# Grouped graph network, gated recurrence, graph aggregation, then top-two expert mixture

A Trainium2 kernel in raw Bass, and a series of changes to it. Each change is traced through the code, then its result is given.

The kernel first runs a grouped graph network over 25 nodes, then a gated recurrence of 256 steps in 32 groups of 8, then a second graph aggregation and a mixture of experts over batch pairs. In the recurrence the tensor engine accumulates an input term, a bias and the recurrent terms of three gates in `g_bank[k]` and `io_bank[k]`, which alternate by group parity `k`. The scalar engine applies Sigmoid and Tanh, and the vector engine updates the cell by a scan into `PB[7]` and produces the new state. Between steps, `fill` on the vector engine and matching pieces on the other engines normalise inputs, build `x2s` and `ys`, and scale and transpose the adjacency into `adjT`. Every engine has its own instruction stream, and counting semaphores such as `h1_ready`, `tanh_ready`, `a_scaled` and `aT_ps` order accesses to shared buffers and PSUM banks.

## The inputs

The reference program's inputs, by name, type and shape:

~~~text
x: float32 [32, 256, 128]
adj: float32 [32, 256, 256]
L0_gnn_W1: float32 [5, 128, 256]
L0_gnn_b1: float32 [5, 256]
L0_gnn_W2: float32 [5, 256, 128]
L0_gnn_b2: float32 [5, 128]
L0_gnn_fusion_w: float32 [5]
L0_ffn_U_i: float32 [128, 128]
L0_ffn_V_i: float32 [128, 128]
L0_ffn_b_i: float32 [128]
L0_ffn_U_f: float32 [128, 128]
L0_ffn_V_f: float32 [128, 128]
L0_ffn_b_f: float32 [128]
L0_ffn_U_c: float32 [128, 128]
L0_ffn_V_c: float32 [128, 128]
L0_ffn_b_c: float32 [128]
L0_ffn_U_o: float32 [128, 128]
L0_ffn_V_o: float32 [128, 128]
L0_ffn_b_o: float32 [128]
L1_gnn_W: float32 [128, 128]
L1_gnn_b: float32 [128]
L1_gnn_alpha: float32 [1]
L1_ffn_gamma: float32 [128]
L1_ffn_beta: float32 [128]
L1_ffn_Wr: float32 [128, 8]
L1_ffn_br: float32 [8]
L1_ffn_W1: float32 [8, 128, 256]
L1_ffn_b1: float32 [8, 256]
L1_ffn_W2: float32 [8, 256, 128]
L1_ffn_b2: float32 [8, 128]
~~~

## The kernel

This version passes the check below. Parts that the changes do not touch are left out, as marked.

~~~python
from contextlib import ExitStack
import concourse.bass as bass
from concourse import mybir
F32 = mybir.dt.float32
F32R = mybir.dt.float32r
BF16 = mybir.dt.bfloat16
F16 = mybir.dt.float16
U32 = mybir.dt.uint32
ALU = mybir.AluOpType
ACT = mybir.ActivationFunctionType
AXX = mybir.AxisListType.X
P = 128
B, T, D = 32, 256, 128
HID = 256
E = 8
GROUPS = [list(range(25)), [0, 1, 2, 3, 4, 5, 6, 7, 8], [0, 9, 10, 11, 12, 13, 14],
          [6, 7, 8, 12, 13, 14], [3, 4, 5, 9, 10, 11]]
NG = len(GROUPS)
NN = 25
OFF = [sum(len(g) for g in GROUPS[:i]) for i in range(NG + 1)]
NP = OFF[-1]
NTILE = -(-NN * B // P)
TT = P // B
STEPS = 8
NGRP = T // STEPS
XPAD = 2
NX = XPAD + T // TT + 4
LN_EPS = 1e-5
SC = 1024.0
LAG = 3
NB2 = B // 2
C_ID = 0
C_SEL = C_ID + P
C_M5 = C_SEL + NP
C_MASK = C_M5 + NG
C_IOTA = C_MASK + 2 * NP
C_ONES = C_IOTA + E
C_SELE = C_ONES + P
C_N = C_SELE + E * P
def runs(nodes):
    out = []
    for j, n in enumerate(nodes):
        if out and out[-1][1] + out[-1][2] == n:
            out[-1][2] += 1
        else:
            out.append([j, n, 1])
    return [tuple(r) for r in out]
RUNS = [(g, j, n, k) for g in range(NG) for j, n, k in runs(GROUPS[g])]
HCHUNKS = [(0, 0, 16), (0, 16, 32)] + [(g, 0, 32) for g in range(1, NG)]
def build(nc, io):
    x_in, adj_in, out = io["x"], io["adj"], io["out"]
    with ExitStack() as ctx:
        def sb(name, shape, dt=F32, where=None):
            return (where or ctx).enter_context(nc.sbuf_tensor(name, shape, dt))
        def psum(name, shape, dt=F32, where=None):
            return (where or ctx).enter_context(nc.psum_tensor(name, shape, dt))
        def sem(name):
            return ctx.enter_context(nc.semaphore(name))
        ln_nodes_d = nc.dram_tensor("ln_nodes_d", (NTILE * P, D), F32, kind="Internal").ap()
        x2_d = nc.dram_tensor("x2_d", ((NGRP + 1) * STEPS * B, D), F32, kind="Internal").ap()
        y_d = nc.dram_tensor("y_d", ((NGRP + 1) * STEPS * B, D), F32, kind="Internal").ap()
# ... lines 62 to 71 left out
        NV = 2 * NG + NG + 2 + 2 * E
# ... lines 73 to 87 left out
        with ExitStack() as rec:
            X = sb("X", [P, NX, D], where=rec)
# ... lines 90 to 94 left out
            S = sb("S", [P, 2, B, 2], where=rec)
            GC = sb("GC", [P, B, 2], where=rec)
# ... lines 97 to 109 left out
            V = sb("V", [P, 3, P], where=pre)
            U = sb("U", [P, 3, P], where=pre)
# ... lines 112 to 126 left out
            def carve(parts, *shape):
                n = 1
                for k in shape:
                    n *= k
                a = arena[0:parts, used[0]:used[0] + n]
                used[0] += n
                names = "abc"[:len(shape)]
                return a.rearrange(f"p ({' '.join(names)}) -> p {' '.join(names)}", **dict(zip(names[1:], shape[1:])))
            XA = carve(NN, B, D)
# ... lines 136 to 138 left out
            Z = carve(P, B, NP)
# ... lines 140 to 145 left out
            R = St[0:NN]
            O = Z
# ... lines 148 to 153 left out
        def pair(name, shape, dt=F32):
            return [sb(f"{name}{i}", shape, dt) for i in range(2)]
# ... lines 156 to 177 left out
        PB = [psum(f"pb{i}", [P, 512]) for i in range(8)]
# ... lines 179 to 210 left out
        g_bank, io_bank = [PB[0], PB[1]], [PB[2], PB[3]]
        io_v = [p[:].rearrange("p (q n) -> p q n", q=2) for p in io_bank]
        def bc(ap, shape):
            return ap.to_broadcast(shape)
        def scan_flat(t):
            return t.rearrange("p b k -> p (b k)")
        nodes = lambda a: a[STEPS * B:, :].rearrange("(c m b) d -> m c (b d)", c=2, b=B)
        y_nodes, x2_nodes = nodes(y_d), nodes(x2_d)
        out_v = out.rearrange("b (c n) d -> n b c d", c=2)
        def iterations(eng, body):
            body(0, 0, 0)
            with eng.Fori(0, NB2 // 2 - 1) as it:
                body(it * 2 + 1, 1, it)
                body(it * 2 + 2, 0, it + 1)
            body(NB2 - 1, 1, NB2 // 2 - 1)
        CC = PB[7][:, 0:2 * B].rearrange("p (b k) -> p b k", k=2)
        block = ctx.enter_context(nc.Block())
        @block.sync
        def _(sp):
            for s in range(TT):
                sp.dma_start(X[s * B:(s + 1) * B, XPAD:XPAD + NTILE, :], x_tok[s, :, 0:NTILE, :]).then_inc(ld_x, 16)
            sp.dma_start(adj25[:], adj_in[:, 0:NN, 0:NN].rearrange("b n m -> n b m")).then_inc(ld_adj25, 16)
            sp.dma_start(const[:], io["consts"]).then_inc(ld_const, 16)
            sp.wait_ge(ln_nodes_ready, 1)
            sp.dma_start(ln_nodes_d.rearrange("(n p) d -> p n d", p=P), lnx[:]).then_inc(ln_nodes_stored, 16)
            sp.wait_ge(ln_nodes_stored, 16)
            sp.dma_start(XA, ln_nodes_d[0:NN * B, :].rearrange("(t b) d -> t b d", b=B)).then_inc(XA_loaded, 16)
            sp.dma_start(aW1[:], io["L0_gnn_W1"].rearrange("g d h -> d g h")).then_inc(ld_wa, 16)
            sp.dma_start(aW2[:], io["L0_gnn_W2"].rearrange("g (c h) d -> h g c d", c=2)).then_inc(ld_wa, 16)
            for s in range(TT):
                sp.dma_start(X[s * B:(s + 1) * B, XPAD + NTILE:XPAD + T // TT, :], x_tok[s, :, NTILE:, :]).then_inc(ld_x, 16)
            for i in range(2):
                sp.dma_start(adjn[i][:], adj_v[:, i]).then_inc(adj_loaded[i], 16)
            def group(G, k, more):
                sp.wait_ge(x2_ready, G + 1)
                sp.dma_start(x2_v[:, bass.ds(G * 2, 2), :], x2s[:]).then_inc(x2_stored, 16)
                sp.wait_ge(y_ready, G + 1)
                sp.dma_start(y_v[:, bass.ds(G * 2, 2), :], ys[:]).then_inc(y_stored, 16)
                if more:
                    sp.wait_ge(a_scaled, G + 1)
                    sp.dma_start(adjn[k][:], adj_v[:, bass.ds(G + 2, 1)].rearrange("n o c m -> n (o c) m")).then_inc(adj_loaded[k], 16)
            with sp.Fori(0, NGRP // 2 - 1) as it:
                for k in range(2):
                    group(it * 2 + k, k, True)
            for k in range(2):
                group(NGRP - 2 + k, k, False)
            group(NGRP, 0, False)
            sp.wait_ge(x2_stored, 16 * (NGRP + 1) + 1)
            sp.wait_ge(y_stored, 16 * (NGRP + 1) + 1)
            def load(f, par):
                sp.dma_start(yr[par][:], y_nodes[:, :, bass.ds(f * (2 * D), 2 * D)]).then_inc(cd_loaded[par], 16)
                sp.dma_start(x2r[par][:], x2_nodes[:, :, bass.ds(f * (2 * D), 2 * D)]).then_inc(cd_loaded[par], 16)
            def store(o, par):
                sp.wait_ge(out_ready, o + 1)
                sp.dma_start(out_v[:, bass.ds(o * 2, 2)], outb[par][:]).then_inc(out_stored[par], 16)
            def iteration(j, par, h):
                if not (isinstance(j, int) and j == NB2 - 1):
                    if not isinstance(j, int) or j + 2 < NB2:
                        sp.wait_ge(ht_ps, j + 1)
                        sp.wait_ge(x3_ready, j + 1)
                        load(j + 2, par)
                if not isinstance(j, int) or j > 0:
                    store(j - 1, 1 - par)
            sp.wait_ge(adjT_ready, 2 * NGRP)
            for f in range(2):
                load(f, f)
            iteration(0, 0, 0)
            with sp.Fori(0, NB2 // 2 - 2) as it:
                iteration(it * 2 + 1, 1, it)
                iteration(it * 2 + 2, 0, it + 1)
# ... lines 281 to 284 left out
            for par in range(2):
                sp.wait_ge(out_stored[par], 16 * NB2 // 2 + 1)
        @block.gpsimd
        def _(pool):
            count = [0]
            def link(ins):
                count[0] += 1
                ins.then_inc(pool_chain, 1)
                pool.wait_ge(pool_chain, count[0])
# ... lines 294 to 310 left out
            tp.memset(h2[:], 0.0).then_inc(h2_ready, 1)
            tp.memset(x2s[:, 0, 0:1], 0.0).then_inc(x2_stored, 1)
            tp.memset(ys[:, 0, 0:1], 0.0).then_inc(y_stored, 1)
            tp.memset(X[:, 0:XPAD, :], 0.0).then_inc(state_ready, 1)
            tp.memset(X[:, XPAD + T // TT:, :], 0.0).then_inc(state_ready, 1)
# ... lines 316 to 338 left out
            link(tp.tensor_copy(ones3[:, P:2 * P], ones[0:3, :]))
            tp.tensor_copy(identb[:], ident).then_inc(setup_ready, 1)
            pool.wait_ge(ld_wb, 16 * len(experts))
            link(tp.tensor_copy(b2p[:, 0, :], b2st[:]))
# ... lines 343 to 352 left out
            def y_power(G):
                pool.wait_ge(y_aggr, G + 1)
                pw(ve_y[:], mv_y[:, :, 1], eps2[:], ALU.add).then_inc(y_vareps, 1)
                pool.wait_ge(y_vareps, G + 1)
                pw(rs_y[:], ve_y[:], mhalf[:], ALU.pow).then_inc(y_rstd, 1)
            with pool.Fori(0, NGRP // 2) as it:
                for k in range(2):
                    G = it * 2 + k
                    pool.wait_ge(degs_ready, G + 1)
                    pw(dinv[:], degs[:], mhalf[:], ALU.pow)
                    pw(sdiag[:], degs[:], bc(alpha[:, 0:1], [P, 2]), ALU.mult).then_inc(dinv_ready, 1)
                    y_power(G)
                    pool.wait_ge(x_aggr, G + 1)
# ... lines 366 to 375 left out
            def m_power(f):
                pool.wait_ge(m_aggr, f + 1)
                pw(ve_m[:], mv_m[:, :, 1], eps4[:], ALU.add).then_inc(m_vareps, 1)
                pool.wait_ge(m_vareps, f + 1)
                pw(rs_m[:], ve_m[:], half4[:], ALU.pow).then_inc(m_rstd, 1)
            def keep_x3(f, par, fh):
                pool.wait_ge(out_stored[par], fh * 16 + 1)
                pw(outb[par][:], x3[par][:], bc(ones[:, 0:1].unsqueeze(2).unsqueeze(3), [P, 2, 2, D]), ALU.mult).then_inc(x3_copied, 1)
# ... lines 384 to 391 left out
        def _(pe):
# ... lines 393 to 401 left out
            for c in range(4):
                mm(PB[2 + c][:, 0:8 * NP], ones[0:NN, :], scan_flat(Dg[:, 8 * c:8 * c + 8, :]), start=True, stop=True).then_inc(dbc_ps, 1)
            pe.wait_ge(ld_small, 16 * 10)
            tr(PB[6][:, 0:P], gw[:], ident)
            tr(PB[6][:, P:P + NV], vrows[:], ident[0:NV, 0:NV]).then_inc(gwT_ps, 1)
            pe.wait_ge(Apk_ready, len(RUNS))
            for c in range(2):
# ... lines 409 to 427 left out
            for i in range(2 * len(HCHUNKS)):
# ... lines 429 to 431 left out
                n = len(GROUPS[g])
                mm(hb[i % 4][:, 0:(b1 - b0) * n], aW1[:, g, (i % 2) * P:(i % 2 + 1) * P], Z[:, b0:b1, OFF[g]:OFF[g + 1]], start=True, stop=True).then_inc(h_ps, 1)
            for i, (g, b0, b1) in enumerate(HCHUNKS):
                pe.wait_ge(h_act, i + 1)
# ... lines 436 to 439 left out
                for c in range(2):
                    m = mm(PB[2 + i % 2][:, 0:(b1 - b0) * n], aW2[:, g, c, :], Hh[:, c, b0:b1, OFF[g]:OFF[g + 1]], start=(c == 0), stop=(c == 1))
                m.then_inc(s_ps, 1)
            pe.wait_ge(s_ready, len(HCHUNKS))
            for c in range(4):
                for i in range(4):
                    q = 4 * c + i
                    m = tr(hb[c][0:2 * NP, i * P:(i + 1) * P], scan_flat(St[:, 2 * q:2 * q + 2, :]), ident)
                m.then_inc(sp_ps, 1)
            pe.wait_ge(bd_ready, 2)
            for c in range(4):
                pe.wait_ge(sp_ready, c + 1)
                bank = (PB[2], PB[3], PB[6], PB[7])[c]
                for i in range(4):
                    q = 4 * c + i
                    m = mm(bank[:, i * 2 * NP:(i + 1) * 2 * NP], Sp[:, q, :], scan_flat(Bd[:, q, :, :]), start=(i == 0), stop=True, skip_group_check=True)
                m.then_inc(z2_ps, 1)
            pe.wait_ge(fused_ready, 1)
            for i in range(NTILE):
                m = tr(PB[4 + i // 4][:, (i % 4) * P:(i % 4 + 1) * P], fused[:, i * TT:(i + 1) * TT, :].rearrange("p t b -> p (t b)"), ident)
                if i in (3, NTILE - 1):
                    m.then_inc(f_ps, 1)
            def x_transpose():
                for i in range(2):
                    m = tr(PB[4][:, i * P:(i + 1) * P], xn[:, i, :], ident)
                m.then_inc(xT_ps, 1)
            def x_gate(k, q):
                o = g_bank[k][:, 0:STEPS * B] if q == 2 else io_v[k][:, q, :]
                mm(o, us[:, q, :], xbuf[:], start=(q != 1), stop=False, skip_group_check=True)
            def biases(k):
                for q in range(3):
                    o = g_bank[k][:, 0:STEPS * B] if q == 2 else io_v[k][:, q, :]
                    mm(o, brow[:, q, :], ones3[:], start=False, stop=False, skip_group_check=True)
            pe.wait_ge(x1_ready, 2)
            pe.wait_ge(xn_ready, 1)
            x_transpose()
            pe.wait_ge(setup_ready, 1)
            pe.wait_ge(xbuf_ready, 1)
            for q in (0, 1, 2):
                x_gate(0, q)
            biases(0)
            pe.wait_ge(state_ready, 3)
            with pe.Fori(0, NGRP // 4) as it:
                for q4 in range(4):
                    G, k = it * 4 + q4, q4 % 2
                    for s in range(STEPS):
                        t = it * (4 * STEPS) + (q4 * STEPS + s)
                        cols = slice(s * B, (s + 1) * B)
                        def gate(q, p, h):
                            o = g_bank[k][:, cols] if q == 2 else io_v[k][:, q, cols]
                            return mm(o, vp[p][:, q, :], h[:], start=False, stop=True, skip_group_check=True)
                        pe.wait_ge(h1_ready, t + 1)
                        for q in (0, 1, 2):
# ... lines 493 to 501 left out
                        m.then_inc(g_ps, 1)
                        if s == 0:
                            for i in range(2):
                                m = tr(PB[5][:, i * P:(i + 1) * P], hs[1 - k][:, i * P:(i + 1) * P], ident)
                            m.then_inc(hT_ps, 1)
                        if s == 1:
                            pe.wait_ge(xn_ready, G + 2)
                            x_transpose()
                        if s in (3, 4, 5):
                            if s == 3:
                                pe.wait_ge(xbuf_ready, G + 2)
                            x_gate(1 - k, s - 3)
                        if s == 7:
                            biases(1 - k)
                        if s == 6:
                            pe.wait_ge(a_scaled, G + 1)
                            for c in range(2):
                                for n in range(2):
                                    m = tr(PB[6][:, c * T + n * P:c * T + (n + 1) * P], adjs[:, n, c * P:(c + 1) * P], ident)
                            m.then_inc(aT_ps, 1)
            pe.wait_ge(h2_ready, T + 1)
            for i in range(2):
                m = tr(PB[5][:, i * P:(i + 1) * P], hs[1][:, i * P:(i + 1) * P], ident)
            m.then_inc(hT_ps, 1)
            H = [[PB[0], PB[1]], [PB[2], PB[3]]]
            yT_b, wbc_b, fa, fb = PB[4], PB[5], PB[6], PB[7]
            def aggregate(f, par, fh):
                pe.wait_ge(cd_loaded[par], fh * 32 + 32)
                for bb in range(2):
                    for c in range(2):
                        m = mm(fa[:, bb * T:(bb + 1) * T], yr[par][:, c, bb * D:(bb + 1) * D],
                               adjT[:, bass.ds(f * 2 + bb, 1), c, :].rearrange("p o n -> p (o n)"),
                               start=(bb == 0 and c == 0), stop=(c == 1), skip_group_check=True)
                m.then_inc(ht_ps, 1)
            def project(f):
                for i in range(4):
                    mm(fb[:, i * P:(i + 1) * P], ones3[:, 0:P], brow[:, 3, :], start=(i == 0), stop=False, skip_group_check=True)
                pe.wait_ge(hts_ready, f + 1)
                for i in range(4):
                    m = mm(fb[:, i * P:(i + 1) * P], hts[:, i * P:(i + 1) * P], gnn_wT[:], start=False, stop=True, skip_group_check=True)
                m.then_inc(c_ps, 1)
            def normed_transpose(f):
                pe.wait_ge(xh_ready, f + 1)
                for i in range(4):
                    m = tr(fa[:, i * P:(i + 1) * P], xh[:, i, :], ident)
                m.then_inc(xhT_ps, 1)
            def logits(f):
                pe.wait_ge(xnT_ready, f + 1)
                for i in range(4):
                    m = mm(fb[:, i * E:(i + 1) * E], xnT[:, i * P:(i + 1) * P], wr[:], start=(i == 0), stop=True, skip_group_check=True)
                m.then_inc(logits_ps, 1)
            def weights_transpose(f):
                pe.wait_ge(wp_ready, f + 1)
                for i in range(4):
                    m = mm(fb[0:3 * E, i * P:(i + 1) * P], wp[:, i, :, :].rearrange("p k e -> p (k e)"), identb[:], start=(i == 0), stop=True, skip_group_check=True)
                m.then_inc(wT_ps, 1)
            def layer1(n, e, par):
                if n is not None:
                    pe.wait_ge(gelu_ready, n)
                for c in range(2):
                    for k, (w, x) in enumerate(((w1hi, xhi), (w1lo, xhi), (w1hi, xlo))):
                        m = mm(H[e % 2][c][:], w[:, e, c * P:(c + 1) * P], x[par][:], start=(k == 0), stop=(k == 2))
                m.then_inc(l1_ps, 1)
            def weight_rows(n, e, par):
                if n is not None:
                    pe.wait_ge(gw_ready, n)
                mm(wbc_b[:], sel_e[:, e, :], wT[par][:], start=True, stop=True).then_inc(wbc_ps, 1)
            def layer2(n, e, par):
                if e == 0:
                    for i in range(3):
                        mm(yT_b[:], b2p[:, i, :], wT[par][:], start=(i == 0), stop=False, skip_group_check=True)
                pe.wait_ge(glo_ready, n + 1)
                k = 0
                for c in range(2):
                    for w, g in ((w2hi, ghi), (w2lo, ghi), (w2hi, glo)):
                        k += 1
                        m = mm(yT_b[:], w[:, e, c, :], g[e % 4][:, c, :], start=False, stop=(e == E - 1 and k == 6), skip_group_check=True)
                m.then_inc(l2_ps, 1)
            def out_transpose(o):
                pe.wait_ge(yT_ready, o + 1)
                for i in range(4):
                    m = tr(fb[:, i * P:(i + 1) * P], yTs[:, i * P:(i + 1) * P], ident)
                m.then_inc(yo_ps, 1)
            pe.wait_ge(adjT_ready, 2 * NGRP)
            pe.wait_ge(x2_ready, NGRP + 1)
            aggregate(0, 0, 0)
# ... lines 588 to 630 left out
        def _(act):
# ... lines 632 to 650 left out
            act.wait_ge(dgs_ready, 1)
            av(dgr[:], dgs[:], ACT.Sqrt).then_inc(dgr_ready, 1)
            act.wait_ge(exp_in, 1)
            av(fe[:], fw[:], ACT.Exp, bias=fmax[:, 0:1], accum_out=fs[:]).then_inc(exp_out, 1)
            for c in range(4):
                act.wait_ge(dbc_ps, c + 1)
                av(scan_flat(Dbc[:, 8 * c:8 * c + 8, :]), PB[2 + c][:, 0:8 * NP], ACT.Copy).then_inc(dbc_sb, 1)
            act.wait_ge(gwT_ps, 1)
            av(gnn_wT[:], PB[6][:, 0:P], ACT.Copy)
            av(vcols[:], PB[6][:, P:P + NV], ACT.Copy).then_inc(gwT_sb, 1)
            act.wait_ge(gwT_sb, 1)
            act.wait_ge(ld_wb, 16 * 6)
            av(w1hi[:], wst[:].rearrange("p (e h) -> p e h", e=E), ACT.Copy).then_inc(whi_ready, 1)
            av(w2hi[:], w2st[:], ACT.Copy).then_inc(whi_ready, 1)
            hb = [PB[4], PB[5], PB[0], PB[1]]
            for i in range(0, 2 * len(HCHUNKS), 2):
                g, b0, b1 = HCHUNKS[i // 2]
                n = len(GROUPS[g])
                act.wait_ge(h_ps, i + 1)
                av(Hh[:, 0, b0:b1, OFF[g]:OFF[g + 1]], hb[i % 4][:, 0:(b1 - b0) * n].rearrange("p (b n) -> p b n", n=n),
                   ACT.Relu, bias=ab1[:, g, 0:1]).then_inc(h_act, 1)
            for c in range(4):
                act.wait_ge(sp_ps, c + 1)
                av(Sp[:, 4 * c:4 * c + 4, :].rearrange("p q d -> p (q d)"), hb[c][0:2 * NP, :], ACT.Copy).then_inc(sp_ready, 1)
            act.wait_ge(z2_ready, 4)
            act.wait_ge(gate_ready, 1)
            for g in range(NG):
                n = len(GROUPS[g])
                dst = fused[:, 0:NN, :].rearrange("p t b -> p b t") if g == 0 else O[:, :, OFF[g]:OFF[g + 1]]
                av(dst, Z2[:, :, OFF[g]:OFF[g + 1]], ACT.Relu, scale=gwt[:, g:g + 1], bias=gb2[:, g:g + 1]).then_inc(relu_ready, 1)
            def x_evacuate():
                return av(xbuf[:], PB[4][:, 0:STEPS * B], ACT.Copy)
            act.wait_ge(xT_ps, 1)
            x_evacuate().then_inc(xbuf_ready, 1)
            act.wait_ge(state_ready, 3)
            act.wait_ge(split_ready, 1)
            with act.Fori(0, NGRP // 4) as it:
                for q4 in range(4):
                    G, k = it * 4 + q4, q4 % 2
                    for s in range(STEPS):
                        t = it * (4 * STEPS) + (q4 * STEPS + s)
                        cols = slice(s * B, (s + 1) * B)
                        act.wait_ge(io_ps, t + 1)
                        av(S[:, :, :, 1], io_v[k][:, :, cols], ACT.Sigmoid, scale=1 / SC)
                        act.wait_ge(g_ps, t + 1)
                        av(GC[:, :, 0], g_bank[k][:, cols], ACT.Tanh, scale=1 / SC).then_inc(gates_ready, 1)
                        act.wait_ge(cell_ready, t + 1)
                        av(tanh_c[:], CC[:, :, 1], ACT.Tanh).then_inc(tanh_ready, 1)
                        if s == 0:
                            act.wait_ge(adj_loaded[k], it * 32 + (q4 // 2 * 16 + 16))
                            av(junk[:], adjn[k][:, 0, :], ACT.Copy, accum_out=deg[:, 0:1])
                        if s == 2:
                            act.wait_ge(xT_ps, G + 2)
                            x_evacuate().then_inc(xbuf_ready, 1)
                        if s == 1:
                            av(junk[:], adjn[k][:, 1, :], ACT.Copy, accum_out=deg[:, 1:2]).then_inc(deg_ready, 1)
                        if s in (6, 7):
                            c = s - 6
                            act.wait_ge(aT_ps, G + 1)
                            av(junk[:, 0:1], ident[:, 0:1], ACT.Copy)
                            av(adjT[:, bass.ds(G, 1), c, :].rearrange("p o n -> p (o n)"), PB[6][:, c * T:(c + 1) * T], ACT.Copy,
                               scale=dinv[:, c:c + 1]).then_inc(adjT_ready, 1)
            def aggregate_evacuate(f):
                act.wait_ge(ht_ps, f + 1)
                av(hts[:], PB[6][:], ACT.Copy).then_inc(hts_ready, 1)
            def scaled_evacuate(f, par):
                act.wait_ge(xhT_ps, f + 1)
                av(xnT[:], PB[6][:], ACT.Identity, scale=gamma, bias=beta).then_inc(xnT_ready, 1)
                av(xhi[par][:], PB[6][:], ACT.Identity, scale=gamma, bias=beta).then_inc(xhi_ready, 1)
            def router_tanh(f):
                act.wait_ge(dif_ready, f + 1)
                av(th[:], dif[:], ACT.Tanh, scale=0.5).then_inc(th_ready, 1)
            def weights_evacuate(f, par):
                act.wait_ge(wT_ps, f + 1)
                av(wT[par][:], PB[7][0:3 * E, :], ACT.Copy).then_inc(wT_ready, 1)
            def upper_half(n, e, ring=True):
                if ring:
                    act.wait_ge(l2_ps, n - 3)
                act.wait_ge(gw_ready, n + 1)
                av(ghi[e % 4][:], Gw[e % 2][:], ACT.Copy).then_inc(ghi_ready, 1)
            def y_evacuate(o):
                act.wait_ge(l2_ps, o * E + E)
                av(yTs[:], PB[4][:], ACT.Copy).then_inc(yT_ready, 1)
            aggregate_evacuate(0)
            scaled_evacuate(0, 0)
            router_tanh(0)
            weights_evacuate(0, 0)
            def iteration(j, par, h):
                first, last = (isinstance(j, int) and j == q for q in (0, NB2 - 1))
                f, fpar = j + 1, 1 - par
                for e in range(E):
# ... lines 742 to 745 left out
                    for c in range(2):
                        a = av(Gl[e % 2][:, c, :], PB[2 * (e % 2) + c][:], ACT.Gelu, bias=eb1[:, e, c:c + 1])
                    a.then_inc(gelu_ready, 1)
                    if not (first and e < 1):
# ... lines 750 to 763 left out
        def _(dve):
            v = nc.vector
            count = [0]
            def link(ins):
                count[0] += 1
                ins.then_inc(chain, 1)
                dve.wait_ge(chain, count[0])
# ... lines 771 to 811 left out
            link(v.tensor_reduce(fmax[:], fw[:], AXX, ALU.max))
            v.tensor_scalar(fmax[:], fmax[:], -1.0, None, ALU.mult).then_inc(exp_in, 1)
            for c in range(2):
                dve.wait_ge(bp_ps, c + 1)
# ... lines 816 to 842 left out
            link(v.reciprocal(fr[:], fs[:]))
            link(v.tensor_scalar(gwt[:], fe[:], fr[:, 0:1], None, ALU.mult))
            v.tensor_tensor(gb2[:], gwt[:], ab2, ALU.mult).then_inc(gate_ready, 1)
            v.tensor_scalar(alpha[:], alpha[:], 1e-10, None, ALU.max)
            for c in range(4):
                dve.wait_ge(z2_ps, c + 1)
# ... lines 849 to 861 left out
            for G in range(2):
                dve.wait_ge(x1_ready, 1)
                for i in range(2):
                    ins = v.bn_stats(st_x[:, i, :], X[:, XPAD + 2 * G + i, :])
                link(ins)
                for i in range(2):
                    ins = v.bn_aggr(mv_x[:, i, :], st_x[:, i, :])
                ins.then_inc(var_first, 1)
                dve.wait_ge((rstd_first, x_rstd)[G], 1)
                if G == 0:
                    for i in range(2):
                        ins = v.tensor_scalar(xn[:, i, :], X[:, XPAD + i, :], mv_x[:, i, 0:1], rs_x[:, i:i + 1], ALU.subtract, ALU.mult)
                    ins.then_inc(xn_ready, 1)
                    dve.wait_ge(xn_ready, 1)
            dve.wait_ge(x1_ready, 2)
            dve.wait_ge(ld_x, 32 * TT)
            dve.wait_ge(state_ready, 3)
            dve.wait_ge(tiny_ready, 3)
            dve.wait_ge(xT_ps, 1)
            def y_norm(G):
                for i in range(2):
                    ins = v.tensor_scalar(ys[:, i, :], x2s[:, i, :], mv_y[:, i, 0:1], rs_y[:, i:i + 1], ALU.subtract, ALU.mult)
                ins.then_inc(y_ready, 1)
            def h_scaled_add(G, i):
                return v.scalar_tensor_tensor(out=x2s[:, i, :], in0=PB[5][:, i * P:(i + 1) * P], scalar=1 / SC,
                                              in1=X[:, bass.ds(G * 2 + i, 1), :].rearrange("p o d -> p (o d)"), op0=ALU.mult, op1=ALU.add)
            def fill(G, k, s, it):
                def x_tile(i):
                    return X[:, bass.ds(G * 2 + (4 + i), 1), :].rearrange("p o d -> p (o d)")
                if s == 0:
                    dve.wait_ge(x_rstd, G + 1)
                    for i in range(2):
                        ins = v.tensor_scalar(xn[:, i, :], x_tile(i), mv_x[:, i, 0:1], rs_x[:, i:i + 1], ALU.subtract, ALU.mult)
                    ins.then_inc(xn_ready, 1)
                if s == 1:
                    dve.wait_ge(hT_ps, G + 1)
                    dve.wait_ge(x2_stored, G * 16 + 1)
                    h_scaled_add(G, 0)
                    h_scaled_add(G, 1).then_inc(x2_ready, 1)
                if s == 2:
                    dve.wait_ge(deg_ready, G + 1)
                    v.scalar_tensor_tensor(out=degs[:], in0=deg[:], scalar=0.0, in1=deg[:], op0=ALU.is_equal, op1=ALU.add).then_inc(degs_ready, 1)
                    dve.wait_ge(x2_ready, G + 1)
                    for i in range(2):
                        ins = v.bn_stats(st_y[:, i, :], x2s[:, i, :])
                    ins.then_inc(y_stats, 1)
                if s in (3, 4):
                    c = s - 3
                    if s == 3:
                        dve.wait_ge(y_stats, G + 1)
                        dve.wait_ge(dinv_ready, G + 1)
                    a = adjn[k][:, c, c * P:(c + 1) * P]
                    ins = v.scalar_tensor_tensor(out=a, in0=ident, scalar=sdiag[:, c:c + 1], in1=a, op0=ALU.mult, op1=ALU.add)
                    if s == 4:
                        ins.then_inc(diag_ready, 1)
                if s == 3:
                    for i in range(2):
                        ins = v.bn_aggr(mv_y[:, i, :], st_y[:, i, :])
                    ins.then_inc(y_aggr, 1)
                if s == 4:
                    dve.wait_ge(y_stored, G * 16 + 1)
                    dve.wait_ge(y_rstd, G + 1)
                    y_norm(G)
                if s == 5:
                    dve.wait_ge(diag_ready, G + 1)
                    for c in range(2):
                        ins = v.tensor_scalar(adjs[:, c, :], adjn[k][:, c, :], dinv[:, c:c + 1], None, ALU.mult)
                    ins.then_inc(a_scaled, 1)
                if s == 6:
                    for i in range(2):
                        ins = v.bn_stats(st_x[:, i, :], x_tile(i + 2))
                    ins.then_inc(x_stats, 1)
                if s == 7:
                    dve.wait_ge(x_stats, G + 1)
                    v.memset(tick[:, 0:1], 0.0)
                    for i in range(2):
                        ins = v.bn_aggr(mv_x[:, i, :], st_x[:, i, :])
                    ins.then_inc(x_aggr, 1)
            with dve.Fori(0, NGRP // 4) as it:
                for q4 in range(4):
                    G, k = it * 4 + q4, q4 % 2
                    for s in range(STEPS):
                        t = it * (4 * STEPS) + (q4 * STEPS + s)
                        cols = slice(s * B, (s + 1) * B)
                        dve.wait_ge(hc_ready, t + 1)
                        dve.wait_ge(gates_ready, t + 2)
                        v.tensor_tensor_scan(scan_flat(CC), scan_flat(S[:, 0]), scan_flat(GC[:]), 0.0, ALU.mult, ALU.add).then_inc(cell_ready, 1)
                        dve.wait_ge(tanh_ready, t + 1)
                        v.scalar_tensor_tensor(out=h1[:], in0=S[:, 1, :, 1], scalar=SC, in1=tanh_c[:], op0=ALU.mult, op1=ALU.mult).then_inc(h1_ready, 1)
                        v.scalar_tensor_tensor(out=hs[k][:, cols], in0=S[:, 1, :, 1], scalar=SC, in1=tanh_c[:], op0=ALU.mult, op1=ALU.mult).then_inc(h32_ready, 1)
                        dve.wait_ge(h32_ready, t + 1)
                        v.tensor_tensor(h2[:], hs[k][:, cols], h1[:], ALU.subtract).then_inc(h2_ready, 1)
                        v.scalar_tensor_tensor(out=GC[:, :, 1], in0=hs[k][:, cols], scalar=1 / SC, in1=CC[:, :, 1], op0=ALU.mult, op1=ALU.mult).then_inc(hc_ready, 1)
                        fill(G, k, s, it)
# ... lines 956 to 960 left out
            for i in range(2):
                ins = v.bn_stats(st_y[:, i, :], x2s[:, i, :])
            link(ins)
            for i in range(2):
                ins = v.bn_aggr(mv_y[:, i, :], st_y[:, i, :])
            ins.then_inc(y_aggr, 1)
            dve.wait_ge(y_rstd, NGRP + 1)
            dve.wait_ge(y_stored, NGRP * 16 + 1)
            y_norm(NGRP)
            ROUTER_LINKS = 11
            def residual(f, par, fh):
                dve.wait_ge(cd_loaded[par], fh * 32 + 32)
                if not isinstance(f, int) or f >= 2:
                    dve.wait_ge(x3_copied, f - 1)
                dve.wait_ge(c_ps, f + 1)
                v.tensor_tensor(x3[par][:], PB[7][:].rearrange("p (b c d) -> p b c d", b=2, c=2),
                                x2r[par][:].rearrange("p c (b d) -> p b c d", b=2), ALU.add).then_inc(x3_ready, 1)
            def statistics(f, par):
                dve.wait_ge(x3_ready, f + 1)
                v.memset(tick_m[:], 0.0)
                for i in range(4):
                    ins = v.bn_stats(st_m[:, i, :], x3[par][:, i // 2, i % 2, :])
                ins.then_inc(m_stats, 1)
                dve.wait_ge(m_stats, f + 1)
                v.memset(tick_m[:], 0.0)
                for i in range(4):
                    ins = v.bn_aggr(mv_m[:, i, :], st_m[:, i, :])
                ins.then_inc(m_aggr, 1)
            def normalise(f, par):
                dve.wait_ge(m_rstd, f + 1)
                for i in range(4):
                    ins = v.tensor_scalar(xh[:, i, :], x3[par][:, i // 2, i % 2, :], mv_m[:, i, 0:1], rs_m[:, i:i + 1], ALU.subtract, ALU.mult)
                ins.then_inc(xh_ready, 1)
            def halves(f, par):
                dve.wait_ge(xhi_ready, f + 1)
                v.tensor_tensor(xlo[par][:], xnT[:], xhi[par][:].bitcast(F32), ALU.subtract).then_inc(xlo_ready, 1)
            def route(f, part):
                done = [0 if part == 0 else 4]
                def rlink(ins):
                    done[0] += 1
                    ins.then_inc(router_chain, 1)
                    dve.wait_ge(router_chain, f * ROUTER_LINKS + done[0])
                if part == 0:
# ... lines 1004 to 1008 left out
                    rlink(ins)
                    v.tensor_tensor(dif[:], top[:, :, 0], top[:, :, 1], ALU.subtract).then_inc(dif_ready, 1)
                    for i in range(4):
                        ins = v.max_index(top_i[:, i, :], top[:, i, :], lg[:, i, :])
# ... lines 1013 to 1027 left out
            def weighted(n, e, ring):
                if ring:
                    dve.wait_ge(glo_ready, n - 1)
                dve.wait_ge(wbc_ps, n + 1)
                dve.wait_ge(gelu_ready, n + 1)
                v.tensor_tensor(Gw[e % 2][:], Gl[e % 2][:], bc(PB[5][:].unsqueeze(1), [P, 2, 4 * P]), ALU.mult).then_inc(gw_ready, 1)
            def lower_half(n, e):
                dve.wait_ge(ghi_ready, n + 1)
                v.tensor_tensor(glo[e % 4][:], Gw[e % 2][:], ghi[e % 4][:].bitcast(F32), ALU.subtract).then_inc(glo_ready, 1)
            def out_add(o, par, oh):
                dve.wait_ge(x3_copied, o + 1)
                dve.wait_ge(yo_ps, o + 1)
                v.tensor_tensor(outb[par][:], PB[7][:].rearrange("p (b c d) -> p b c d", b=2, c=2), outb[par][:], ALU.add).then_inc(out_ready, 1)
# ... lines 1041 to 1088 left out
_INS = ["x", "adj", "L0_gnn_W1", "L0_gnn_b1", "L0_gnn_W2", "L0_gnn_b2", "L0_gnn_fusion_w",
# ... lines 1090 to 1092 left out
def kernel(**inputs):
    import numpy as np
    import concourse.bacc as bacc
    from concourse.bass_utils import run_bass_kernel_spmd
    nc = bacc.Bacc("TRN2", target_bir_lowering=False, num_devices=1)
    arrays = {f"in_{n}": np.ascontiguousarray(inputs[n]) for n in _INS}
    arrays["in_consts"] = constants()
    io = {n[3:]: nc.dram_tensor(n, a.shape, F32, kind="ExternalInput").ap() for n, a in arrays.items()}
    io["out"] = nc.dram_tensor("out", (B, T, D), F32, kind="ExternalOutput").ap()
    build(nc, io)
    return run_bass_kernel_spmd(nc, [arrays], core_ids=[0]).results[0]["out"]
~~~

## The check

Each version is built for the chip and then run in the instruction-level simulator with its race detector on. The run must end, and the outputs must be finite and agree with the reference within bounds. A version can fail by a data race (a PSUM bank conflict among them), a semaphore race, a deadlock, NaN or inf, wrong values, a read of memory that it has not written, or a refusal by the build. The simulator fills memory that was never written with NaN and refuses most reads of bytes that still belong to an earlier tile.

## Change 1, to the kernel above

This one passes the check and is taken as given; a later change starts from it.

~~~diff
--- before.py
+++ after.py
@@ -878,10 +878,11 @@
             dve.wait_ge(state_ready, 3)
             dve.wait_ge(tiny_ready, 3)
             dve.wait_ge(xT_ps, 1)
+            def y_norm_tile(i):
+                return v.tensor_scalar(ys[:, i, :], x2s[:, i, :], mv_y[:, i, 0:1], rs_y[:, i:i + 1], ALU.subtract, ALU.mult)
             def y_norm(G):
-                for i in range(2):
-                    ins = v.tensor_scalar(ys[:, i, :], x2s[:, i, :], mv_y[:, i, 0:1], rs_y[:, i:i + 1], ALU.subtract, ALU.mult)
-                ins.then_inc(y_ready, 1)
+                y_norm_tile(0)
+                y_norm_tile(1).then_inc(y_ready, 1)
             def h_scaled_add(G, i):
                 return v.scalar_tensor_tensor(out=x2s[:, i, :], in0=PB[5][:, i * P:(i + 1) * P], scalar=1 / SC,
                                               in1=X[:, bass.ds(G * 2 + i, 1), :].rearrange("p o d -> p (o d)"), op0=ALU.mult, op1=ALU.add)
~~~

## Change 2, on top of change 1

~~~diff
--- before.py
+++ after.py
@@ -247,7 +247,7 @@
                 sp.wait_ge(y_ready, G + 1)
                 sp.dma_start(y_v[:, bass.ds(G * 2, 2), :], ys[:]).then_inc(y_stored, 16)
                 if more:
-                    sp.wait_ge(a_scaled, G + 1)
+                    sp.wait_ge(a_scaled, G * 2 + 2)
                     sp.dma_start(adjn[k][:], adj_v[:, bass.ds(G + 2, 1)].rearrange("n o c m -> n (o c) m")).then_inc(adj_loaded[k], 16)
             with sp.Fori(0, NGRP // 2 - 1) as it:
                 for k in range(2):
@@ -463,21 +463,21 @@
                 for i in range(2):
                     m = tr(PB[4][:, i * P:(i + 1) * P], xn[:, i, :], ident)
                 m.then_inc(xT_ps, 1)
-            def x_gate(k, q):
-                o = g_bank[k][:, 0:STEPS * B] if q == 2 else io_v[k][:, q, :]
-                mm(o, us[:, q, :], xbuf[:], start=(q != 1), stop=False, skip_group_check=True)
             def biases(k):
                 for q in range(3):
                     o = g_bank[k][:, 0:STEPS * B] if q == 2 else io_v[k][:, q, :]
-                    mm(o, brow[:, q, :], ones3[:], start=False, stop=False, skip_group_check=True)
+                    mm(o, brow[:, q, :], ones3[:], start=(q != 1), stop=False, skip_group_check=True)
+            def x_gate(k, q):
+                o = g_bank[k][:, 0:STEPS * B] if q == 2 else io_v[k][:, q, :]
+                mm(o, us[:, q, :], xbuf[:], start=False, stop=False, skip_group_check=True)
             pe.wait_ge(x1_ready, 2)
             pe.wait_ge(xn_ready, 1)
             x_transpose()
             pe.wait_ge(setup_ready, 1)
             pe.wait_ge(xbuf_ready, 1)
+            biases(0)
             for q in (0, 1, 2):
                 x_gate(0, q)
-            biases(0)
             pe.wait_ge(state_ready, 3)
             with pe.Fori(0, NGRP // 4) as it:
                 for q4 in range(4):
@@ -511,13 +511,13 @@
                             if s == 3:
                                 pe.wait_ge(xbuf_ready, G + 2)
                             x_gate(1 - k, s - 3)
-                        if s == 7:
+                        if s == 2:
                             biases(1 - k)
-                        if s == 6:
-                            pe.wait_ge(a_scaled, G + 1)
+                        if s in (6, 7):
+                            n = s - 6
+                            pe.wait_ge(a_scaled, G * 2 + (n + 1))
                             for c in range(2):
-                                for n in range(2):
-                                    m = tr(PB[6][:, c * T + n * P:c * T + (n + 1) * P], adjs[:, n, c * P:(c + 1) * P], ident)
+                                m = tr(PB[5 - n][:, (2 + c) * P:(3 + c) * P], adjs[:, n, c * P:(c + 1) * P], ident)
                             m.then_inc(aT_ps, 1)
             pe.wait_ge(h2_ready, T + 1)
             for i in range(2):
@@ -705,11 +705,13 @@
                         if s == 1:
                             av(junk[:], adjn[k][:, 1, :], ACT.Copy, accum_out=deg[:, 1:2]).then_inc(deg_ready, 1)
                         if s in (6, 7):
-                            c = s - 6
-                            act.wait_ge(aT_ps, G + 1)
+                            n = s - 6
+                            act.wait_ge(aT_ps, G * 2 + (n + 1))
                             av(junk[:, 0:1], ident[:, 0:1], ACT.Copy)
-                            av(adjT[:, bass.ds(G, 1), c, :].rearrange("p o n -> p (o n)"), PB[6][:, c * T:(c + 1) * T], ACT.Copy,
-                               scale=dinv[:, c:c + 1]).then_inc(adjT_ready, 1)
+                            for c in range(2):
+                                a = av(adjT[:, bass.ds(G, 1), c, n * P:(n + 1) * P].rearrange("p o n -> p (o n)"), PB[5 - n][:, (2 + c) * P:(3 + c) * P], ACT.Copy,
+                                       scale=dinv[:, c:c + 1])
+                            a.then_inc(adjT_ready, 1)
             def aggregate_evacuate(f):
                 act.wait_ge(ht_ps, f + 1)
                 av(hts[:], PB[6][:], ACT.Copy).then_inc(hts_ready, 1)
@@ -899,6 +901,7 @@
                     dve.wait_ge(x2_stored, G * 16 + 1)
                     h_scaled_add(G, 0)
                     h_scaled_add(G, 1).then_inc(x2_ready, 1)
+                    v.bn_stats(st_x[:, 0, :], x_tile(2))
                 if s == 2:
                     dve.wait_ge(deg_ready, G + 1)
                     v.scalar_tensor_tensor(out=degs[:], in0=deg[:], scalar=0.0, in1=deg[:], op0=ALU.is_equal, op1=ALU.add).then_inc(degs_ready, 1)
@@ -922,16 +925,15 @@
                 if s == 4:
                     dve.wait_ge(y_stored, G * 16 + 1)
                     dve.wait_ge(y_rstd, G + 1)
-                    y_norm(G)
+                    y_norm_tile(0)
                 if s == 5:
+                    y_norm_tile(1).then_inc(y_ready, 1)
                     dve.wait_ge(diag_ready, G + 1)
-                    for c in range(2):
-                        ins = v.tensor_scalar(adjs[:, c, :], adjn[k][:, c, :], dinv[:, c:c + 1], None, ALU.mult)
-                    ins.then_inc(a_scaled, 1)
+                if s in (5, 6):
+                    c = s - 5
+                    v.tensor_scalar(adjs[:, c, :], adjn[k][:, c, :], dinv[:, c:c + 1], None, ALU.mult).then_inc(a_scaled, 1)
                 if s == 6:
-                    for i in range(2):
-                        ins = v.bn_stats(st_x[:, i, :], x_tile(i + 2))
-                    ins.then_inc(x_stats, 1)
+                    v.bn_stats(st_x[:, 1, :], x_tile(3)).then_inc(x_stats, 1)
                 if s == 7:
                     dve.wait_ge(x_stats, G + 1)
                     v.memset(tick[:, 0:1], 0.0)
~~~

This change issues `biases` before `x_gate`, handles `adjs` in two halves through `PB[5]` and `PB[4]`, and spreads the `st_x` and `ys` work over more steps. Two things are to be checked: whether `biases(1 - k)` at `s == 2` opens its banks after their last read and before any `x_gate`, and whether each `PB[5 - n]` transpose is ordered against every other access to that bank.

In group `G`, `biases(1 - k)` sets `start` for `q` 0 and 2, which clears the bits of both banks of the other parity. Their last reads are the Sigmoid and Tanh of step `8G - 1`. At `s == 2` the PE has passed `pe.wait_ge(h1_ready, t + 1)` with `t = 8G + 2`; `h1_ready` rises behind `tanh_ready`, and the scalar FIFO puts those reads ahead of it. In group 0 the set-up's readers stand ahead of step 0 in their queues. `x_gate(1 - k, s - 3)` follows at 3, 4 and 5 with `start=False`, so it adds.

`h_scaled_add` reads `PB[5]` at `s == 1`; the vector engine waits for `x2_ready` before the group's first `a_scaled`, which `n = 0` awaits. `x_evacuate` reads `PB[4]`, and the PE waits for `xbuf_ready` at `s == 3`, before `n = 1`.

The scalar engine reads the halves at steps `8G + 6` and `8G + 7`, behind `aT_ps`. The PE next writes `PB[5]` at `8G + 8` and `PB[4]` at `8G + 9`; each waits through `h1_ready` for a Tanh issued after the read. After the last group the next write of `PB[5]` waits for `h2_ready` of `T + 1`, and that of `PB[4]` for `adjT_ready` of `2 * NGRP`.

Verdict: it passes the check.

Result: the version passed the check.

## Change 3, on top of change 2

~~~diff
--- before.py
+++ after.py
@@ -475,9 +475,9 @@
             x_transpose()
             pe.wait_ge(setup_ready, 1)
             pe.wait_ge(xbuf_ready, 1)
-            biases(0)
             for q in (0, 1, 2):
                 x_gate(0, q)
+            biases(0)
             pe.wait_ge(state_ready, 3)
             with pe.Fori(0, NGRP // 4) as it:
                 for q4 in range(4):
@@ -684,6 +684,7 @@
             x_evacuate().then_inc(xbuf_ready, 1)
             act.wait_ge(state_ready, 3)
             act.wait_ge(split_ready, 1)
+            av(tanh_c[:], alpha[:, 0:1].to_broadcast([P, B]), ACT.Sigmoid)
             with act.Fori(0, NGRP // 4) as it:
                 for q4 in range(4):
                     G, k = it * 4 + q4, q4 % 2
~~~

This change issues the three `x_gate(0, q)` calls before `biases(0)` ahead of the loop and adds a Sigmoid activation from `alpha` into `tanh_c`. Two things are to be checked: whether the `start` flags of `x_gate` and `biases` leave both terms summed in the first group's banks, and whether `alpha` is written before the added activation reads it.

Ahead of the loop the PE runs `x_gate(0, q)` for `q` 0, 1 and 2 and then `biases(0)`, all into `PB[2]` and `PB[0]`. `x_gate` passes `start=False`; `biases` passes `start=(q != 1)`. The Trainium skill's page "PSUM — Partial Sum Buffer" states that a starting matmul clears the written-bits of its whole 2 KiB bank on the 32-partition quadrants that it writes, and that a matmul without the flag overwrites where the bit is clear. So the bias for `q = 0` clears all 512 columns of `PB[2]` and overwrites its half, `q = 1` finds clear bits and overwrites the other half, and `q = 2` overwrites in `PB[0]`. The products of `us` and `xbuf` are gone.

The vector engine writes `alpha` ahead of the `xn` write that raises `xn_ready`. The PE awaits that before `x_transpose()`, and the scalar engine awaits `xT_ps`, so the read of `alpha` is ordered.

The gates of steps 0 to 7 therefore hold only bias and recurrent terms. The state carries the missing input into later steps, and the outputs leave the bounds.

Verdict: it gives wrong values.

Result: the version gave wrong values.

~~~text
output 0 (32, 256, 128): relative error 3.025e-02 (under 2e-2 is asked for); farthest at (13, 9, 4): -0.2151760458946228 for -1.2773172855377197
~~~

## Change 4, on top of change 2

~~~diff
--- before.py
+++ after.py
@@ -684,6 +684,7 @@
             x_evacuate().then_inc(xbuf_ready, 1)
             act.wait_ge(state_ready, 3)
             act.wait_ge(split_ready, 1)
+            av(tanh_c[:], alpha[:, 0:1].to_broadcast([P, B]), ACT.Sigmoid)
             with act.Fori(0, NGRP // 4) as it:
                 for q4 in range(4):
                     G, k = it * 4 + q4, q4 % 2
~~~

This change adds one Sigmoid activation, from a broadcast of `alpha[:, 0:1]` into `tanh_c`, on the scalar engine just before its recurrent loop. Two things are to be checked: whether the waits ahead of it order the last write of `alpha` before its read, and whether its write to `tanh_c` is replaced by the step's Tanh before `tanh_ready` lets the vector engine read that buffer.

The vector engine writes `alpha` in `v.tensor_scalar(alpha[:], alpha[:], 1e-10, None, ALU.max)`. Later in its strict FIFO come `bn_stats` instructions, whose `link(ins)` waits for completion, and the `G == 0` write of `xn`, which raises `xn_ready` to 1. The PE holds its first `x_transpose()` behind `pe.wait_ge(xn_ready, 1)`, and that transpose raises `xT_ps`. The scalar engine passes `act.wait_ge(xT_ps, 1)` before `x_evacuate()`, which stands ahead of the added activation. The write of `alpha` is complete when it is read; the Pool engine's use of `alpha` for `sdiag` is another read.

The added activation fills `tanh_c` and carries no `then_inc`, so no count shifts. At step 0 the scalar engine then runs the Sigmoid into `S` and the Tanh into `GC`, waits for `cell_ready` of 1, and runs the Tanh into the whole of `tanh_c` that raises `tanh_ready`. The vector engine first reads `tanh_c` behind `dve.wait_ge(tanh_ready, t + 1)`, with `t = 0`, and gets the Tanh.

Verdict: it passes the check.

Result: the version passed the check.
